# State-space scan block, then a mixed-filter spectral block, over an image batch

A Trainium2 kernel in Tile, and a series of changes to it. Each change is traced through the code, then its result is given.

`block0` walks each image in chunks of T = 512 positions: projections and a short convolution on the Tensor engine, activations and exponentials on the Activation engine, recurrences as `tensor_tensor_scan` on the Vector engine, and products split between the Vector engine and GpSimd. Every step is a closure filed in `todo` under a slot number and a phase, and `tc.manual_schedule()` issues them slot by slot in the listed phase order. A chunk's recurrences take NP = 16 slots, one pair of scans per slot, while other chunks are prepared and finished alongside. PSUM is shared by two `pp` tiles, one `y`, one `pt` and two two-bank `da` tiles, so each new tile depends on the readers of an older one; Tile adds the waits. `finish` normalises an image and derives its filter weights, and `block1` applies the mixed filter through transforms written as matmuls. The check's batch has at least three images of 32 chunks each.

## The inputs

The reference program's inputs, by name, type and shape:

~~~text
x: float32 [4, 128, 128, 128]
L0_conv_mlp_w1: float32 [256, 128]
L0_conv_mlp_b1: float32 [256]
L0_conv_mlp_w2: float32 [128, 256]
L0_conv_mlp_b2: float32 [128]
L0_conv_in_proj_w: float32 [512, 128]
L0_conv_conv_w: float32 [256, 1, 4]
L0_conv_conv_b: float32 [256]
L0_conv_x_proj_w: float32 [40, 256]
L0_conv_dt_proj_w: float32 [256, 8]
L0_conv_dt_proj_b: float32 [256]
L0_conv_A_log: float32 [256, 16]
L0_conv_D: float32 [256]
L0_conv_out_proj_w: float32 [128, 256]
L0_conv_gn_w: float32 [128]
L0_conv_gn_b: float32 [128]
L1_conv_gn_gamma: float32 [256]
L1_conv_gn_beta: float32 [256]
L1_conv_agg_w: float32 [128, 256]
L1_conv_agg_b: float32 [128]
L1_conv_wg_w: float32 [4, 128]
L1_conv_wg_b: float32 [4]
L1_conv_filt_w: float32 [4, 128, 128, 65, 2]
L1_conv_residual_weight: float32 []
~~~

## The kernel

This version passes the check below.

~~~python
from collections import defaultdict
from contextlib import ExitStack
from functools import partial
from types import SimpleNamespace
import concourse.bass as bass
import concourse.tile as tile
from concourse import mybir
from concourse._compat import with_exitstack
F32 = mybir.dt.float32
AF = mybir.ActivationFunctionType
ALU = mybir.AluOpType
AX = mybir.AxisListType
PSUM = bass.MemoryType.PSUM
DRAM = bass.MemoryType.DRAM
P = 128
T = 512
DG = 32
SQ = 4
NP = 16
CC = 8
EPS = 1e-5
@with_exitstack
def kernel_body(ctx: ExitStack, tc: tile.TileContext, a: dict, out: bass.AP):
    nc = tc.nc
    x = a["x"]
    B, C, H, W = x.shape
    L = H * W
    NCH = L // T
    DI = a["mlp_w1T"].shape[1]
    NH = DI // P
    NS = (a["x_wT"].shape[1] - a["dt_wT"].shape[0]) // 2
    NG = NS // SQ
    ND = P // DG
    R = a["dt_wT"].shape[0]
    NX = R + 2 * NS
    KC = a["conv_wT"].shape[0]
    HALO = KC - 1
    WF = W // 2 + 1
    NF = a["wg_wT"].shape[1]
    cpool = ctx.enter_context(tc.tile_pool(name="const", bufs=1))
    dpool = ctx.enter_context(tc.tile_pool(name="dram", bufs=1, space=DRAM))
    loads = [0]
    def const(name, shape, src):
        t = cpool.tile(shape, F32, tag=name, name=name)
        eng = (nc.sync, nc.scalar)[loads[0] % 2]
        loads[0] += 1
        eng.dma_start(out=t, in_=src)
        return t
    def col(name):
        n = a[name].shape[0] // P
        return const(name, [P, n], a[name].rearrange("(j p) -> p j", p=P))
    w1 = const("w1", [P, DI], a["mlp_w1T"])
    b1 = col("mlp_b1")
    w2 = const("w2", [P, NH, C], a["mlp_w2T"].rearrange("(j p) c -> p j c", p=P))
    b2 = col("mlp_b2")
    win = const("win", [P, 2 * DI], a["in_wT"])
    cb = col("conv_b")
    wx = const("wx", [P, NH, NX], a["x_wT"].rearrange("(j p) r -> p j r", p=P))
    wdt = const("wdt", [R, DI], a["dt_wT"])
    bdt = col("dt_b")
    alog = const("alog", [P, NH * NG * ND], a["alog_q"])
    sel = const("sel", [P, DG], a["c_sel"])
    dvec = col("D")
    wo = const("wo", [P, NH, C], a["out_wT"].rearrange("(j p) c -> p j c", p=P))
    gnw = col("gn_w")
    gnb = col("gn_b")
    ident = const("ident", [P, P], a["c_ident"])
    g0 = const("g0", [P, P], a["c_g0"])
    g1 = const("g1", [P, P], a["c_g1"])
    gam = col("gn_gamma")
    bet = col("gn_beta")
    wagg = const("wagg", [P, 2, C], a["agg_wT"].rearrange("(j p) o -> p j o", p=P))
    bagg = col("agg_b")
    wwg = const("wwg", [P, NF], a["wg_wT"])
    bwg = const("bwg", [P, NF], a["wg_b"].partition_broadcast(P))
    resw = const("resw", [P, 1], a["residual_weight"].partition_broadcast(P))
    eps = cpool.tile([P, 1], F32, tag="eps", name="eps")
    nc.vector.memset(eps, EPS)
    ones = cpool.tile([P, P], F32, tag="ones", name="ones")
    nc.vector.memset(ones, 1.0)
    amat = cpool.tile([P, NH * NG * ND], F32, tag="amat", name="amat")
    nc.scalar.activation(amat, alog, AF.Exp)
    nc.vector.tensor_scalar_mul(amat, amat, -1.0)
    diag = cpool.tile([P, NH, P], F32, tag="diag", name="diag")
    for j in range(NH):
        nc.vector.tensor_scalar_mul(diag[:, j, :], ident, dvec[:, j : j + 1])
    wck = cpool.tile([P, KC, DI], F32, tag="wck", name="wck")
    with tc.tile_pool(name="taps", bufs=1) as taps:
        cwb = taps.tile([P, KC, DI], F32, tag="cwb", name="cwb")
        nc.sync.dma_start(out=cwb, in_=a["conv_wT"].partition_broadcast(P))
        for t in range(KC):
            nc.vector.tensor_mul(wck[:, t, :], win[:, 0:DI], cwb[:, t, :])
    weff0 = cpool.tile([P, C], F32, tag="weff0", name="weff0")
    nc.vector.tensor_scalar_mul(weff0, wagg[:, 0, :], gam[:, 0:1])
    nc.vector.scalar_tensor_tensor(weff0, wagg[:, 1, :], gam[:, 1:2], weff0, ALU.mult, ALU.add)
    bias0 = cpool.tile([P, 1], F32, tag="bias0", name="bias0")
    wts = [cpool.tile([P, NF], F32, tag=f"wts{b}", name=f"wts{b}") for b in range(B)]
    x1 = [dpool.tile([C, H, W], F32, tag=f"x1_{b}", name=f"x1_{b}") for b in range(B)]
    x1flat = [t.rearrange("c h w -> c (h w)") for t in x1]
    xflat = x.rearrange("b c h w -> b c (h w)")
    shared = SimpleNamespace(**{k: v for k, v in locals().items() if k not in ("ctx", "tc")})
    block0(tc, shared)
    block1(tc, shared)
def block0(tc, s):
    nc, B, NCH, NH, NS, NG, ND, R, NX, KC, HALO, C, L, NF, DI = (
        s.nc, s.B, s.NCH, s.NH, s.NS, s.NG, s.ND, s.R, s.NX, s.KC, s.HALO, s.C, s.L, s.NF, s.DI,
    )
    NT = T // P
    with ExitStack() as ctx:
        def pool(name, bufs, **kw):
            return ctx.enter_context(tc.tile_pool(name=name, bufs=bufs, **kw))
        p1 = pool("p1", 1)
        p2 = pool("p2", 2)
        hpool = pool("hb", 4)
        tiny = pool("tiny", 2)
        dbc = pool("dbc", 2, space=DRAM)
        dob = pool("dob", 2, space=DRAM)
        psp = pool("psp", 2, space=PSUM)
        psy = pool("psy", 1, space=PSUM)
        pst = pool("pst", 1, space=PSUM)
        psd = pool("psd", 2, space=PSUM)
        def psum(n):
            return psp.tile([P, T], F32, tag="pp", name=f"pp_{n}")
        pb0 = psum("bias0")
        for j in range(2):
            nc.tensor.matmul(pb0[:, 0:1], s.wagg[:, j, :], s.bet[:, j : j + 1], start=j == 0, stop=j == 1)
        nc.vector.tensor_add(s.bias0, pb0[:, 0:1], s.bagg)
        st = {}
        stats = {}
        outs = {}
        def replicated(ap):
            return ap.rearrange("d (o t) -> o d t", o=1).to_broadcast([SQ, DG, T])
        def pre(k):
            b, i = divmod(k, NCH)
            d = st[k] = {}
            ps = {}
            def load():
                xt = d["xt"] = p1.tile([P, T], F32, tag="xt", name=f"xt_{k}")
                nc.sync.dma_start(out=xt, in_=s.xflat[b, :, i * T : (i + 1) * T])
            def h1_mm():
                for j in range(NH):
                    ps["h", j] = psum(f"h1_{k}_{j}")
                    nc.tensor.matmul(ps["h", j], s.w1[:, j * P : (j + 1) * P], d["xt"], start=True, stop=True)
            def h1_act():
                d["h1"] = p1.tile([P, NH, T], F32, tag="h1", name=f"h1_{k}")
                for j in range(NH):
                    nc.scalar.activation(d["h1"][:, j, :], ps["h", j], AF.Relu, bias=s.b1[:, j : j + 1])
            def xm_mm():
                ps["xm"] = psum(f"xm_{k}")
                for j in range(NH):
                    nc.tensor.matmul(ps["xm"], s.w2[:, j, :], d["h1"][:, j, :], start=j == 0, stop=j == NH - 1)
            def xm_act():
                xm = d["xm"] = p2.tile([P, HALO + T], F32, tag="xm", name=f"xm_{k}")
                if i == 0:
                    nc.vector.memset(xm[:, 0:HALO], 0.0)
                else:
                    nc.scalar.copy(xm[:, 0:HALO], st[k - 1]["xm"][:, T : T + HALO])
                nc.scalar.activation(xm[:, HALO:], ps["xm"], AF.Identity, bias=s.b2)
            def z_mm():
                for j in range(NH):
                    ps["z", j] = psum(f"z_{k}_{j}")
                    w = s.win[:, DI + j * P : DI + (j + 1) * P]
                    nc.tensor.matmul(ps["z", j], w, d["xm"][:, HALO:], start=True, stop=True)
            def z_act():
                d["zs"] = p2.tile([P, NH, T], F32, tag="zs", name=f"zs_{k}", bufs=3)
                for j in range(NH):
                    nc.scalar.copy(d["zs"][:, j, :], ps["z", j])
            def cv_mm(j):
                ps["cv", j] = psum(f"cv_{k}_{j}")
                for t in range(KC):
                    w = s.wck[:, t, j * P : (j + 1) * P]
                    nc.tensor.matmul(ps["cv", j], w, d["xm"][:, t : t + T], start=t == 0, stop=t == KC - 1)
            def silu_act():
                u = d["u"] = p2.tile([P, NH, T], F32, tag="u", name=f"u_{k}")
                for j in range(NH):
                    nc.scalar.activation(u[:, j, :], ps["cv", j], AF.Silu, bias=s.cb[:, j : j + 1])
                nc.scalar.activation(d["zs"], d["zs"], AF.Silu)
            def xd_mm():
                ps["xd"] = psum(f"xd_{k}")
                for j in range(NH):
                    nc.tensor.matmul(
                        ps["xd"][0:NX, :], s.wx[:, j, :], d["u"][:, j, :], start=j == 0, stop=j == NH - 1
                    )
            def xd_act():
                xd = d["xd"] = p2.tile([NX, T], F32, tag="xd", name=f"xd_{k}")
                nc.scalar.copy(xd, ps["xd"][0:NX, :])
                bc = d["bc"] = dbc.tile([2, NS, T], F32, tag="bc", name=f"bc_{k}")
                nc.sync.dma_start(out=bc.rearrange("q s t -> (q s) t"), in_=xd[R:NX, :])
            def bc_load():
                for q, tag in enumerate("BC"):
                    t = d[tag] = p2.tile([P, NG - 1 + q, T], F32, tag=f"r{tag}", name=f"r{tag}_{k}")
                    for g in range(1 - q, NG):
                        rows = d["bc"][q, g * SQ : (g + 1) * SQ, :].rearrange("s (o t) -> s o t", o=1)
                        nc.sync.dma_start(out=t[:, g - 1 + q, :], in_=rows.to_broadcast([SQ, DG, T]))
            def dt_mm():
                for j in range(NH):
                    ps["dt", j] = psum(f"dt_{k}_{j}")
                    nc.tensor.matmul(
                        ps["dt", j], s.wdt[:, j * P : (j + 1) * P], d["xd"][0:R, :], start=True, stop=True
                    )
            def dt_act():
                delta = d["dn"] = p1.tile([P, NH, T], F32, tag="delta", name=f"delta_{k}")
                d["dd"] = dbc.tile([2, DI, T], F32, tag="dd", name=f"dd_{k}")
                for j in range(NH):
                    nc.scalar.activation(delta[:, j, :], ps["dt", j], AF.Softplus, bias=s.bdt[:, j : j + 1])
                for j in range(NH):
                    nc.sync.dma_start(out=d["dd"][0, j * P : (j + 1) * P, :], in_=delta[:, j, :])
            def xd_turn():
                ps["xt"] = turned(f"xdt_{k}")
                for t in range(NT):
                    nc.tensor.transpose(ps["xt"][:, t, 0:NX], d["xd"][:, t * P : (t + 1) * P], s.ident[0:NX, 0:NX])
            def xd_turn_act():
                d["xdt"] = p1.tile([P, NT, NX], F32, tag="xdt", name=f"xdt_{k}")
                nc.scalar.copy(d["xdt"], ps["xt"][:, :, 0:NX])
            def du_turn(h):
                ps["dut"] = turned(f"dut_{k}_{h}")
                for t in range(2):
                    for j in range(NH):
                        at = (2 * h + t) * P
                        nc.tensor.transpose(
                            ps["dut"][:, 2 * t + j, :], d["dn"][:, j, at : at + P], s.ident
                        )
            def bt_act(h, n0, n1):
                if h == n0 == 0:
                    d["bt"] = p2.tile([P, NT, NH * ND, SQ, DG], F32, tag="bt", name=f"bt_{k}")
                for n in range(n0, n1):
                    t, q = divmod(n, SQ)
                    src = ps["dut"][:, 2 * t : 2 * t + 2, :].rearrange("p j (g d) -> p (j g) d", d=DG)
                    nc.scalar.activation(
                        d["bt"][:, 2 * h + t, :, q, :], src, AF.Copy, scale=d["xdt"][:, 2 * h + t, R + q : R + q + 1]
                    )
            def du_pool(j):
                du = d["dn"][:, j, :]
                nc.gpsimd.tensor_tensor(du, du, d["u"][:, j, :], ALU.mult)
                nc.sync.dma_start(out=d["dd"][1, j * P : (j + 1) * P, :], in_=du)
            def rep_load(j):
                for q, tag in enumerate(("delta", "du")):
                    t = d[tag, j] = p2.tile([P, ND, T], F32, tag=f"r{tag}", name=f"r{tag}_{k}_{j}")
                    for g in range(ND):
                        r = j * P + g * DG
                        nc.sync.dma_start(out=t[:, g, :], in_=replicated(d["dd"][q, r : r + DG, :]))
            return [
                (-9, "pe", load), (-7, "pe", h1_mm), (-6, "act", h1_act), (-5, "pe", xm_mm), (-4, "act", xm_act),
                (-3, "pe", z_mm), (-2, "act", z_act), (-1, "pe", partial(cv_mm, 0)), (0, "pe", partial(cv_mm, 1)),
                (2, "act", silu_act), (3, "pe", xd_mm), (4, "act", xd_act), (5, "pe", dt_mm), (5, "pe", xd_turn),
                (5, "act", bc_load), (6, "act", dt_act), (7, "act", xd_turn_act), (7, "pool", partial(du_pool, 0)),
                (7, "pool", partial(du_pool, 1)), (8, "turn", partial(du_turn, 0)), (9, "act", partial(rep_load, 0)),
                (8, "pool", partial(bt_act, 0, 0, 3)), (9, "act", partial(bt_act, 0, 3, 4)),
                (10, "act", partial(bt_act, 0, 4, 7)), (11, "act", partial(bt_act, 0, 7, 8)),
                (12, "turn", partial(du_turn, 1)), (12, "act", partial(bt_act, 1, 0, 3)),
                (13, "act", partial(bt_act, 1, 3, 4)), (14, "act", partial(bt_act, 1, 4, 8)),
                (16, "pe", partial(rep_load, 1)),
            ]
        def turned(n):
            return pst.tile([P, NT, P], F32, tag="pt", name=f"pt_{n}")
        def place(r, p):
            return (p - r) % ND
        def dbu(u):
            k, r = divmod(u, NH * NG)
            j, r = divmod(r, NG)
            d = st[k]
            hb = d["hb", j, r] = hpool.tile([P, ND, T], F32, tag="hb", name=f"hb_{k}_{j}_{r}")
            p = 1
            while p < NG:
                m = place(r, p)
                n = min(NG - p, ND - m)
                nc.gpsimd.tensor_tensor(
                    hb[:, p : p + n, :], d["du", j][:, m : m + n, :], d["B"][:, p - 1 : p - 1 + n, :], ALU.mult
                )
                p += n
        def pair(n):
            k, r = divmod(n, NP)
            u, p = divmod(r, ND // 2)
            j, r = divmod(u, NG)
            return k, j, r, 2 * p
        def dbu_turn(n):
            k, j, r, p = pair(n)
            d = st[k]
            ps = d["ps", j, r, p] = psd.tile([P, 2, T], F32, tag="da", name=f"ps_{k}_{j}_{r}_{p}")
            if p == 0:
                for t in range(NT):
                    src = d["bt"][:, t, j * ND + place(r, 0), :, :].rearrange("p s d -> p (s d)")
                    nc.tensor.transpose(ps[:, 0, t * P : (t + 1) * P], src, s.ident)
        def exps(n):
            k, j, r, p = pair(n)
            d = st[k]
            for q in range(2):
                m = place(r, p + q)
                if p + q:
                    da = d["ps", j, r, p][:, q, :]
                else:
                    da = d["da0"] = p2.tile([P, T], F32, tag="da", name=f"da_{k}_{j}_{r}")
                c = (j * NG + p + q) * ND + m
                nc.scalar.activation(da, d["delta", j][:, m, :], AF.Exp, scale=s.amat[:, c : c + 1])
        def scans(n):
            k, j, r, p = pair(n)
            d = st[k]
            hb = d["hb", j, r][:, p : p + 2, :]
            ps = d.pop(("ps", j, r, p))
            dve = p > 0 and not (k % 2 and j == 1 and r == 2)
            last = d["last", j, r, p] = tiny.tile([P, 2], F32, tag=f"st{j}_{r}_{p}", name=f"st_{k}_{j}_{r}_{p}")
            h = ps if dve else p2.tile([P, 2, T], F32, tag="h", name=f"h_{k}_{j}_{r}_{p}")
            for q in range(2):
                da, b = (ps, hb[:, q, :]) if p + q else (d.pop("da0"), ps[:, q, :])
                da = da[:, q, :] if p + q else da
                init = 0.0 if k % NCH == 0 else st[k - 1]["last", j, r, p][:, q : q + 1]
                nc.vector.tensor_tensor_scan(h[:, q, :], da, b, init, ALU.mult, ALU.add)
            eng = nc.vector if dve else nc.gpsimd
            eng.tensor_tensor(hb, h, d["C"][:, p : p + 2, :], ALU.mult)
            nc.scalar.copy(last, h[:, :, T - 1])
        def sums(u):
            k, r = divmod(u, NH * NG)
            j, r = divmod(r, NG)
            d = st[k]
            if r == 0:
                y = d["y", j] = psy.tile([P, T], F32, tag="y", name=f"y_{k}_{j}")
                nc.tensor.matmul(y, s.diag[:, j, :], d["u"][:, j, :], start=True, stop=False)
            y = d["y", j]
            for p in range(ND):
                m = place(r, p)
                nc.tensor.matmul(
                    y[m * DG : (m + 1) * DG, :], s.sel, d["hb", j, r][:, p, :], start=False, stop=r == NG - 1
                )
        def post(k):
            b, i = divmod(k, NCH)
            d = st[k]
            def gate(j):
                nc.vector.tensor_mul(d["zs"][:, j, :], d["zs"][:, j, :], d["y", j])
            def o_mm():
                d["po"] = psum(f"o_{k}")
                for j in range(NH):
                    nc.tensor.matmul(d["po"], s.wo[:, j, :], d["zs"][:, j, :], start=j == 0, stop=j == NH - 1)
            def o_act():
                if i == 0:
                    stats[b] = tiny.tile([P, NCH, 6], F32, tag="stats", name=f"stats_{b}")
                    outs[b] = dob.tile([C, L], F32, tag="ob", name=f"ob_{b}")
                d["o"] = p2.tile([P, T], F32, tag="o", name=f"o_{k}", bufs=3)
                nc.scalar.copy(d["o"], d["po"])
                nc.sync.dma_start(out=outs[b][:, i * T : (i + 1) * T], in_=d["o"])
            def o_stats():
                nc.vector.bn_stats(stats[b][:, i, :], d["o"])
                st.pop(k - 1, None)
            return [
                (26, "gate", partial(gate, 0)), (34, "gate", partial(gate, 1)), (36, "pe", o_mm), (36, "act", o_act),
                (50, "dve", o_stats),
            ]
        def group_norm(b, mat, which, stat, at, then):
            g = {}
            def small(n, m=1):
                g[n] = tiny.tile([P, m], F32, tag=n, name=f"{n}_{which}_{b}")
                return g[n]
            def aggregate():
                nc.vector.bn_aggr(small("mv", 2), stat().rearrange("p n q -> p (n q)"))
            def mean_mm():
                ps = g["ps"] = psum(f"gm_{which}_{b}")
                nc.tensor.matmul(ps[:, 0:1], mat, g["mv"][:, 0:1], start=True, stop=True)
            def spread_act():
                mv = g["mv"]
                nc.scalar.copy(small("mean"), g["ps"][:, 0:1])
                q = small("q")
                nc.scalar.activation(q, mv[:, 0:1], AF.Square, scale=-1.0, bias=g["mean"])
                nc.scalar.activation(q, q, AF.Identity, bias=mv[:, 1:2])
            def var_mm():
                ps = g["ps"] = psum(f"gv_{which}_{b}")
                nc.tensor.matmul(ps[:, 0:1], mat, g["q"], start=True, stop=True)
            def root_act():
                nc.scalar.activation(small("rstd"), g["ps"][:, 0:1], AF.Sqrt, bias=s.eps)
            def invert():
                nc.vector.reciprocal(g["rstd"], g["rstd"])
                then(g["mean"], g["rstd"])
            return [
                (at, "dve", aggregate), (at, "end", mean_mm), (at + 1, "act", spread_act), (at + 3, "pe", var_mm),
                (at + 3, "act", root_act), (at + 3, "dve", invert),
            ]
        def finish(b):
            g = {}
            def start(mean, rstd):
                for n in ("scale", "bias"):
                    g[n] = tiny.tile([P, 1], F32, tag=n, name=f"{n}_{b}")
                nc.scalar.activation(g["scale"], s.gnw, AF.Identity, scale=rstd)
                nc.scalar.activation(g["bias"], mean, AF.Identity, scale=g["scale"])
                nc.scalar.activation(g["bias"], g["bias"], AF.Identity, scale=-1.0, bias=s.gnb)
                g["stat"] = tiny.tile([P, NCH, 6], F32, tag="stats1", name=f"stats1_{b}")
            def norm_load(i):
                xr = g["x", i] = p2.tile([P, T], F32, tag="xr", name=f"xr_{b}_{i}")
                o = g["o", i] = p2.tile([P, T], F32, tag="o", name=f"of_{b}_{i}", bufs=3)
                nc.sync.dma_start(out=xr, in_=s.xflat[b, :, i * T : (i + 1) * T])
                nc.sync.dma_start(out=o, in_=outs[b][:, i * T : (i + 1) * T])
            def norm_act(i):
                nc.scalar.activation(g["o", i], g["o", i], AF.Silu, bias=g["bias"], scale=g["scale"])
            def norm_mm(i):
                g["px", i] = psum(f"xr_{b}_{i}")
                nc.tensor.matmul(g["px", i], s.ident, g.pop(("x", i)), start=True, stop=True)
            def norm_dve(i):
                o = g.pop(("o", i))
                nc.vector.tensor_add(o, o, g.pop(("px", i)))
                nc.vector.bn_stats(g["stat"][:, i, :], o)
                nc.sync.dma_start(out=s.x1flat[b][:, i * T : (i + 1) * T], in_=o)
            def middle(mean, rstd):
                g["mean"] = mean
                g["weff"] = tiny.tile([P, C], F32, tag="weff", name=f"weff_{b}")
                nc.scalar.activation(g["weff"], s.weff0, AF.Identity, scale=rstd)
                g["acc"] = tiny.tile([P, NCH], F32, tag="acc", name=f"acc_{b}")
            def bias_mm():
                g["ps"] = psum(f"bv_{b}")
                nc.tensor.matmul(g["ps"][:, 0:1], g["weff"], g["mean"], start=True, stop=True)
            def bias_act():
                g["bv"] = tiny.tile([P, 1], F32, tag="bv", name=f"bv_{b}")
                nc.scalar.activation(g["bv"], g["ps"][:, 0:1], AF.Identity, scale=-1.0, bias=s.bias0)
            def agg_load(i):
                x1 = g["x1", i] = p2.tile([P, T], F32, tag="xr", name=f"x1_{b}_{i}")
                nc.sync.dma_start(out=x1, in_=s.x1flat[b][:, i * T : (i + 1) * T])
            def agg_mm(i):
                ps = g["pa", i] = psum(f"agg_{b}_{i}")
                nc.tensor.matmul(ps, g["weff"], g.pop(("x1", i)), start=True, stop=True)
            def agg_act(i):
                ps = g.pop(("pa", i))
                nc.scalar.activation(ps, ps, AF.Relu, bias=g["bv"], accum_out=g["acc"][:, i : i + 1])
            def pool_dve():
                g["pooled"] = tiny.tile([P, 1], F32, tag="pooled", name=f"pooled_{b}")
                nc.vector.reduce_sum(g["pooled"], g["acc"], axis=AX.X)
            def pool_act():
                g["pbc"] = tiny.tile([P, P], F32, tag="pbc", name=f"pbc_{b}")
                nc.scalar.activation(g["pbc"], s.ones, AF.Identity, scale=g["pooled"])
            def logits_mm():
                g["ps"] = psum(f"lg_{b}")
                nc.tensor.matmul(g["ps"][:, 0:NF], g["pbc"], s.wwg, start=True, stop=True)
            def logits_dve():
                lg = g["lg"] = tiny.tile([P, NF], F32, tag="lg", name=f"lg_{b}")
                mx = g["mx"] = tiny.tile([P, 1], F32, tag="mx", name=f"mx_{b}")
                nc.vector.scalar_tensor_tensor(lg, g["ps"][:, 0:NF], 1.0 / L, s.bwg, ALU.mult, ALU.add)
                nc.vector.reduce_max(mx, lg, axis=AX.X)
            def softmax_act():
                mx, lg = g["mx"], g["lg"]
                nc.scalar.mul(mx, mx, -1.0)
                total = g["total"] = tiny.tile([P, 1], F32, tag="total", name=f"total_{b}")
                nc.scalar.activation(lg, lg, AF.Exp, bias=mx, accum_out=total)
            def softmax_dve():
                nc.vector.reciprocal(g["total"], g["total"])
            def weights_act():
                nc.scalar.activation(s.wts[b], g["lg"], AF.Identity, scale=g["total"])
            todo = group_norm(b, s.g0, 0, lambda: stats[b], NP + 7, start)
            for i in range(NCH):
                c = (2 + i // 2) * NP
                r = i % 2
                todo += [
                    (c - 3 + r, "pe", partial(norm_load, i)), (c + 2, "act", partial(norm_act, i)),
                    (c + 7, "pe", partial(norm_mm, i)), (c + 8, "gate", partial(norm_dve, i)),
                ]
            c += NP
            todo += group_norm(b, s.g1, 1, lambda: g["stat"], c - 8, middle)
            todo += [(c - 4, "pe", bias_mm), (c - 4, "act", bias_act)]
            for i in range(NCH):
                todo += [
                    (c + 4, "dve", partial(agg_load, i)), (c + 7, "pe", partial(agg_mm, i)),
                    (c + 8, "act", partial(agg_act, i)),
                ]
                c += NP * (i % 2)
            return todo + [
                (c, "dve", pool_dve), (c + 1, "act", pool_act), (c + 4, "pe", logits_mm), (c + 4, "dve", logits_dve),
                (c + 5, "act", softmax_act), (c + 6, "dve", softmax_dve), (c + 7, "act", weights_act),
            ]
        n_chunks = B * NCH
        todo = defaultdict(list)
        for k in range(n_chunks):
            for at, phase, f in pre(k) + post(k):
                todo[at + (k - 1) * NP, phase].append(f)
        for b in range(B):
            for at, phase, f in finish(b):
                todo[at + (b + 1) * NCH * NP, phase].append(f)
        for n in range(n_chunks * NP):
            todo[n - 1, "exps"].append(partial(exps, n))
            todo[n - 1, "turn"].append(partial(dbu_turn, n))
            todo[n, "scans"].append(partial(scans, n))
            if n % 2 == 0:
                todo[n - 2, "dbu"].append(partial(dbu, n // 2))
            else:
                todo[n + 2, "sums"].append(partial(sums, n // 2))
        slots = [n for n, _ in todo]
        with tc.manual_schedule():
            for n in range(min(slots), max(slots) + 1):
                for phase in ("turn", "sums", "pe", "exps", "act", "pool", "dbu", "gate", "scans", "dve", "end"):
                    for f in todo[n, phase]:
                        f()
def block1(tc, s):
    nc, B, C, H, W, WF, NF = s.nc, s.B, s.C, s.H, s.W, s.WF, s.NF
    filt = s.a["filt_w"].rearrange("f c h w q -> h f c (w q)")
    with ExitStack() as ctx:
        def pool(name, bufs, **kw):
            return ctx.enter_context(tc.tile_pool(name=name, bufs=bufs, **kw))
        p1 = pool("fc", 1)
        p2 = pool("f2", 2)
        p3 = pool("f3", 3)
        psa = pool("psa", 2, space=PSUM)
        psx = pool("psx", 2, space=PSUM)
        psz = pool("psz", 2, space=PSUM)
        pso = pool("pso", 2, space=PSUM)
        def const(name, shape):
            t = p1.tile(shape, F32, tag=name, name=name)
            nc.sync.dma_start(out=t, in_=s.a[name])
            return t
        fh = const("c_fh", [H, 2 * H])
        fwr = const("c_fwr", [W, 2 * WF])
        fwi = const("c_fwi", [W, 2 * WF])
        ihc = const("c_ihc", [H, H])
        ihs = const("c_ihs", [H, H])
        iw = const("c_iw", [W, W])
        def load(c0):
            ft = p2.tile([H, NF, CC, 2 * WF], F32, tag="ft", name=f"ft_{c0}")
            for f in range(NF):
                nc.sync.dma_start(out=ft[:, f], in_=filt[:, f, c0 : c0 + CC, :])
            return ft
        def load_x(c0, b):
            xt = p3.tile([H, CC, W], F32, tag="xt1", name=f"xt1_{c0}_{b}", bufs=4)
            nc.sync.dma_start(out=xt, in_=s.x1[b][c0 : c0 + CC].rearrange("c h w -> h c w"))
            return xt
        def forward(c0, b, ft, xt):
            n = f"{c0}_{b}"
            wb = p2.tile([H, CC, 2 * WF], F32, tag="wb", name=f"wb_{n}")
            nc.vector.tensor_scalar_mul(wb, ft[:, 0], s.wts[b][0:H, 0:1])
            for f in range(1, NF):
                nc.vector.scalar_tensor_tensor(wb, ft[:, f], s.wts[b][0:H, f : f + 1], wb, ALU.mult, ALU.add)
            xs = p2.tile([H, CC, 2, WF], F32, tag="xs", name=f"xs_{n}")
            for m in range(0, CC, 2):
                pa = psa.tile([W, 2, 2 * H], F32, tag="pa", name=f"pa_{n}_{m}")
                for q in range(2):
                    nc.tensor.matmul(pa[:, q, :], xt[:, m + q, :], fh, start=True, stop=True)
                sa = p3.tile([W, 2, 2 * H], F32, tag="sa", name=f"sa_{n}_{m}")
                nc.scalar.copy(sa, pa)
                px = psx.tile([H, 2, 2 * WF], F32, tag="px", name=f"px_{n}_{m}")
                for q in range(2):
                    nc.tensor.matmul(px[:, q, :], sa[:, q, 0:H], fwr, start=True, stop=False)
                    nc.tensor.matmul(px[:, q, :], sa[:, q, H:], fwi, start=False, stop=True)
                nc.scalar.copy(xs[:, m : m + 2].rearrange("h c q k -> h c (q k)"), px)
            return wb, xs
        def multiply(c0, b, wb, xs):
            n = f"{c0}_{b}"
            def t(tag, k=WF):
                return p2.tile([H, CC, k], F32, tag=tag, name=f"{tag}_{n}")
            wv = wb.rearrange("h c (k q) -> h c k q", q=2)
            wre, wim = wv[:, :, :, 0], wv[:, :, :, 1]
            sq = p2.tile([H, CC, 2, WF], F32, tag="sq", name=f"sq_{n}")
            nc.scalar.activation(sq, xs, AF.Square)
            re, im = t("re"), t("im")
            nc.gpsimd.tensor_tensor(re, sq[:, :, 0, :], sq[:, :, 1, :], ALU.subtract)
            nc.vector.scalar_tensor_tensor(im, xs[:, :, 0, :], 2.0, xs[:, :, 1, :], ALU.mult, ALU.mult)
            rr, ii, ri, ir = t("rr"), t("ii"), t("ri"), t("ir")
            nc.gpsimd.tensor_tensor(rr, re, wre, ALU.mult)
            nc.vector.tensor_tensor(ii, im, wim, ALU.mult)
            nc.gpsimd.tensor_tensor(ri, re, wim, ALU.mult)
            nc.vector.tensor_tensor(ir, im, wre, ALU.mult)
            y1, y2 = t("y1", W), t("y2", W)
            nc.vector.tensor_tensor(y1[:, :, 0:WF], rr, ii, ALU.subtract)
            nc.gpsimd.tensor_tensor(y1[:, :, WF:], ri[:, :, 1 : WF - 1], ir[:, :, 1 : WF - 1], ALU.add)
            nc.vector.tensor_tensor(y2[:, :, 0:WF], ri, ir, ALU.add)
            nc.gpsimd.tensor_tensor(y2[:, :, WF:], ii[:, :, 1 : WF - 1], rr[:, :, 1 : WF - 1], ALU.subtract)
            return y1, y2
        def inverse(c0, b, xt, y1, y2):
            n = f"{c0}_{b}"
            ot = p2.tile([H, CC, W], F32, tag="ot", name=f"ot_{n}")
            for m in range(0, CC, 4):
                pz = psz.tile([W, 4, H], F32, tag="pz", name=f"pz_{n}_{m}")
                for q in range(4):
                    nc.tensor.matmul(pz[:, q, :], y1[:, m + q, :], ihc, start=True, stop=False)
                    nc.tensor.matmul(pz[:, q, :], y2[:, m + q, :], ihs, start=False, stop=True)
                sz = p3.tile([W, 4, H], F32, tag="sz", name=f"sz_{n}_{m}")
                nc.scalar.copy(sz, pz)
                po = pso.tile([H, 4, W], F32, tag="po", name=f"po_{n}_{m}")
                for q in range(4):
                    nc.tensor.matmul(po[:, q, :], sz[:, q, :], iw, start=True, stop=True)
                nc.vector.scalar_tensor_tensor(
                    ot[:, m : m + 4], xt[:, m : m + 4], s.resw[0:H], po, ALU.mult, ALU.add
                )
            nc.sync.dma_start(out=s.out[b, c0 : c0 + CC].rearrange("c h w -> h c w"), in_=ot)
        units = [(c0, b) for c0 in range(0, C, CC) for b in range(B)]
        fts = {0: load(0)}
        xts = {units[0]: load_x(*units[0])}
        spectra = {}
        for n in range(len(units) + 1):
            if n + 1 < len(units):
                c0, b = units[n + 1]
                if c0 not in fts:
                    fts[c0] = load(c0)
                xts[c0, b] = load_x(c0, b)
            if n < len(units):
                c0, b = units[n]
                spectra[c0, b] = forward(c0, b, fts[c0], xts[c0, b])
            if n:
                u = units[n - 1]
                y1, y2 = multiply(*u, *spectra.pop(u))
                inverse(*u, xts.pop(u), y1, y2)
def _layout(inputs):
    import numpy as np
    v = {k: np.asarray(x) for k, x in inputs.items()}
    p0 = {k[len("L0_conv_"):]: x for k, x in v.items() if k.startswith("L0_conv_")}
    p1 = {k[len("L1_conv_"):]: x for k, x in v.items() if k.startswith("L1_conv_")}
    _, C, H, W = v["x"].shape
    out = {
        "x": v["x"],
        "mlp_w1T": p0["mlp_w1"].T,
        "mlp_w2T": p0["mlp_w2"].T,
        "in_wT": p0["in_proj_w"].T,
        "conv_wT": p0["conv_w"][:, 0, :].T,
        "alog_q": p0["A_log"].reshape(2, 4, 32, 4, 4).transpose(4, 2, 0, 3, 1).reshape(128, 32),
        "x_wT": p0["x_proj_w"].T,
        "dt_wT": p0["dt_proj_w"].T,
        "dt_b": p0["dt_proj_b"],
        "out_wT": p0["out_proj_w"].T,
        "agg_wT": p1["agg_w"].T,
        "wg_wT": p1["wg_w"].T,
        "residual_weight": p1["residual_weight"].reshape(1),
    }
    for k in ("mlp_b1", "mlp_b2", "conv_b", "D", "gn_w", "gn_b"):
        out[k] = p0[k]
    for k in ("gn_gamma", "gn_beta", "agg_b", "wg_b", "filt_w"):
        out[k] = p1[k]
    def groups(n):
        g = np.arange(C) // (C // n)
        return (g[:, None] == g[None, :]) * (n / C)
    def angle(n, rows, cols):
        return 2 * np.pi * ((np.asarray(rows)[:, None] * np.asarray(cols)[None, :]) % n) / n
    h, w, k = np.arange(H), np.arange(W), np.arange(W // 2 + 1)
    ah, aw, ai = angle(H, h, h), angle(W, w, k), angle(W, k, w)
    twice = np.where((k == 0) | (k == W // 2), 1.0, 2.0)[:, None]
    consts = {
        "c_ident": np.eye(C),
        "c_sel": np.tile(np.eye(32), (4, 1)),
        "c_g0": groups(4),
        "c_g1": groups(16),
        "c_fh": np.concatenate([np.cos(ah), -np.sin(ah)], 1) / np.sqrt(H),
        "c_fwr": np.concatenate([np.cos(aw), -np.sin(aw)], 1) / np.sqrt(W),
        "c_fwi": np.concatenate([np.sin(aw), np.cos(aw)], 1) / np.sqrt(W),
        "c_ihc": np.cos(ah) / np.sqrt(H),
        "c_ihs": -np.sin(ah) / np.sqrt(H),
        "c_iw": np.concatenate([twice * np.cos(ai), -2.0 * np.sin(ai[1:-1])], 0) / np.sqrt(W),
    }
    out |= {k: np.asarray(x, np.float32) for k, x in consts.items()}
    return {k: np.ascontiguousarray(x) for k, x in out.items()}
def kernel(**inputs):
    import numpy as _np
    import concourse.bacc as _bacc
    from concourse.bass_utils import run_bass_kernel_spmd as _run
    nc = _bacc.Bacc("TRN2", target_bir_lowering=False, num_devices=1)
    arrays, args = {}, {}
    for name, v in _layout(inputs).items():
        arrays[f"in_{name}"] = v
        args[name] = nc.dram_tensor(f"in_{name}", v.shape, mybir.dt.from_np(v.dtype), kind="ExternalInput").ap()
    shape = arrays["in_x"].shape
    out = nc.dram_tensor("out_0", shape, F32, kind="ExternalOutput").ap()
    with tile.TileContext(nc) as tc:
        kernel_body(tc, args, out)
    r = _run(nc, [arrays], core_ids=[0])
    return _np.asarray(r.results[0]["out_0"])
~~~

## The check

Each version is built for the chip and then run in the instruction-level simulator with its race detector on. The run must end, and the outputs must be finite and agree with the reference within bounds. A version can fail by a data race (a PSUM bank conflict among them), a semaphore race, a deadlock, NaN or inf, wrong values, a read of memory that it has not written, or a refusal by the build. The simulator fills memory that was never written with NaN and refuses most reads of bytes that still belong to an earlier tile. Tile gives a tile its slot at its first write; tiles of one tag take their slots in the order in which the code first writes them, while other ready work may be reordered; a deadlock over slots is found when the kernel is built.

## Change 1, to the kernel above

~~~diff
--- before.py
+++ after.py
@@ -118,7 +118,7 @@
         psp = pool("psp", 2, space=PSUM)
         psy = pool("psy", 1, space=PSUM)
         pst = pool("pst", 1, space=PSUM)
-        psd = pool("psd", 2, space=PSUM)
+        psd = pool("psd", 1, space=PSUM)
         def psum(n):
             return psp.tile([P, T], F32, tag="pp", name=f"pp_{n}")
         pb0 = psum("bias0")
@@ -129,7 +129,7 @@
         stats = {}
         outs = {}
         def replicated(ap):
-            return ap.rearrange("d (o t) -> o d t", o=1).to_broadcast([SQ, DG, T])
+            return ap.rearrange("d (o t) -> d o t", o=1).to_broadcast([DG, SQ, T])
         def pre(k):
             b, i = divmod(k, NCH)
             d = st[k] = {}
~~~

The change gives the `psd` pool one buffer in place of two and makes `replicated` put the channel axis outside the `SQ` broadcast axis instead of inside it. Two things are to be checked: whether every reader of one pair's `da` tile can run before the next pair's first write needs its slot, and whether `rdelta` and `rdu` share the partition order of `rB`, `amat` and `sel`.

`dbu_turn` and `exps` of pair n are filed at slot n - 1 and `scans` at slot n; inside a slot, "turn" and "exps" precede "scans". Pair 0's `da` tile is last touched by Vector scans, so pair 1 gets the slot. Pair 1 has p = 2: `dve` is true, `h` is the `da` tile, and `nc.scalar.copy(last, h[:, :, T - 1])` reads it in slot 1.

Slot 1 opens with pair 2's transposes, which need the one `da` slot, held by pair 1. Pair 2's exponential for q = 1 writes the same unplaced tile and waits on the Activation engine. That queue is strict FIFO by the Trainium skill's PSUM page, so pair 1's copy stands behind it. The slot is not free until that copy has run: one slot, two live tiles, and nothing moves.

`rB`, `amat` and `sel` put state s and channel d on partition 32 * s + d; `replicated` now gives 4 * d + s. This second fault spoils values only, and the deadlock is met first, when the kernel is built.

Verdict: it deadlocks.

Result: the version deadlocked.

~~~text
DeadlockException: Deadlock detected!
Tile ps_0_0_1_0_350 (needed by I-351, InstMatmult from kernel.py::283) is waiting for a slot of tag 'da' of pool 'psd' (bufs=1); all of that tag's slots are held by ps_0_0_0_2_324.
If the tiles on a line above must be live at the same time, raise bufs= for their tag or give some of them another tag.
  line 650, in kernel: with tile.TileContext(nc) as tc:
~~~

## Change 2, to the kernel above

~~~diff
--- before.py
+++ after.py
@@ -242,14 +242,14 @@
             return [
                 (-9, "pe", load), (-7, "pe", h1_mm), (-6, "act", h1_act), (-5, "pe", xm_mm), (-4, "act", xm_act),
                 (-3, "pe", z_mm), (-2, "act", z_act), (-1, "pe", partial(cv_mm, 0)), (0, "pe", partial(cv_mm, 1)),
-                (2, "act", silu_act), (3, "pe", xd_mm), (4, "act", xd_act), (5, "pe", dt_mm), (5, "pe", xd_turn),
-                (5, "act", bc_load), (6, "act", dt_act), (7, "act", xd_turn_act), (7, "pool", partial(du_pool, 0)),
-                (7, "pool", partial(du_pool, 1)), (8, "turn", partial(du_turn, 0)), (9, "act", partial(rep_load, 0)),
-                (8, "pool", partial(bt_act, 0, 0, 3)), (9, "act", partial(bt_act, 0, 3, 4)),
-                (10, "act", partial(bt_act, 0, 4, 7)), (11, "act", partial(bt_act, 0, 7, 8)),
-                (12, "turn", partial(du_turn, 1)), (12, "act", partial(bt_act, 1, 0, 3)),
-                (13, "act", partial(bt_act, 1, 3, 4)), (14, "act", partial(bt_act, 1, 4, 8)),
-                (16, "pe", partial(rep_load, 1)),
+                (2, "act", silu_act), (3, "pe", xd_mm), (4, "act", xd_act), (5, "pe", dt_mm), (5, "act", bc_load),
+                (6, "act", dt_act), (7, "pool", partial(du_pool, 0)), (8, "pool", partial(du_pool, 1)),
+                (9, "act", partial(rep_load, 0)), (16, "pe", partial(rep_load, 1)),
+                (5, "pe", xd_turn), (5, "act", xd_turn_act), (9, "pe", partial(du_turn, 0)),
+                (9, "act", partial(bt_act, 0, 0, 2)), (10, "act", partial(bt_act, 0, 2, 4)),
+                (11, "act", partial(bt_act, 0, 4, 8)), (12, "pe", partial(du_turn, 1)),
+                (12, "act", partial(bt_act, 1, 0, 2)), (13, "act", partial(bt_act, 1, 2, 6)),
+                (14, "act", partial(bt_act, 1, 6, 8)),
             ]
         def turned(n):
             return pst.tile([P, NT, P], F32, tag="pt", name=f"pt_{n}")
@@ -479,7 +479,7 @@
         slots = [n for n, _ in todo]
         with tc.manual_schedule():
             for n in range(min(slots), max(slots) + 1):
-                for phase in ("turn", "sums", "pe", "exps", "act", "pool", "dbu", "gate", "scans", "dve", "end"):
+                for phase in ("sums", "turn", "pe", "exps", "act", "pool", "dbu", "gate", "scans", "dve", "end"):
                     for f in todo[n, phase]:
                         f()
 def block1(tc, s):
~~~

The change moves `xd_turn_act`, `du_pool(1)`, `du_turn` and the `bt_act` pieces to other slots or phases, and issues the "sums" phase before "turn". Two things are to be checked: whether both `du_pool` products are in `d["dn"]` before `du_turn` reads it, and whether each tile in the single `pt` slot has had its last reader issued before the next transpose needs that slot.

Counting slots from a chunk's `(k - 1) * NP`, `du_pool(0)` is issued in slot 7 and `du_pool(1)` in slot 8, each overwriting its half of `d["dn"]`. `du_turn(0)` and `du_turn(1)` follow in slots 9 and 12. Tile orders these reads after the earlier writes, so both halves hold products.

The `pt` slot has three tenants per chunk. `xd_turn` and its reader `xd_turn_act` are in slot 5, "pe" before "act". `du_turn(0)` fills it in slot 9, and pieces 0-2, 2-4 and 4-8 read it in slots 9 to 11. `du_turn(1)` fills it in slot 12, and pieces 0-2, 2-6 and 6-8 finish in slot 14; the next claim is slot 21. Each claim follows its predecessor's last reader.

"sums" waits on `hb` products issued two and three slots earlier and on a `gate` one slot earlier, never on transposes behind it. `mean_mm` can wait in slot 7 for `pp` tiles that `agg_act` frees in slot 8; only `exps`, which reads no transpose, is queued ahead there. In slot 9 `todo` lists `du_turn(0)` ahead of the next chunk's `h1_mm`, so the pieces of slots 9 to 11 wait for no transpose behind a `pp` claim of those slots.

Verdict: it passes the check.

Result: the version passed the check.

## Change 3, on top of change 2

~~~diff
--- before.py
+++ after.py
@@ -341,7 +341,7 @@
                 nc.vector.bn_stats(stats[b][:, i, :], d["o"])
                 st.pop(k - 1, None)
             return [
-                (26, "gate", partial(gate, 0)), (34, "gate", partial(gate, 1)), (36, "pe", o_mm), (36, "act", o_act),
+                (26, "gate", partial(gate, 0)), (34, "gate", partial(gate, 1)), (35, "pe", o_mm), (36, "act", o_act),
                 (50, "dve", o_stats),
             ]
         def group_norm(b, mat, which, stat, at, then):
~~~

The change issues `o_mm` one slot earlier, at 35 instead of 36, and leaves `o_act` at 36. Two things are to be checked: whether both `gate` calls have written `d["zs"]` from finished `y` sums before `o_mm` reads it, and whether the two `pp` slots, now taken by `o_mm` ahead of `xd_mm`, are always freed by instructions not queued behind a waiting one.

For chunk k the last `sums` into its two `y` tiles are issued in slots 16k + 9 and 16k + 17. `gate(0)` follows in 16k + 10 and `gate(1)` in 16k + 18, and `o_mm` stands in 16k + 19 "pe". Tile orders each `gate` after its sums and `o_mm` after both writes of `d["zs"]`.

In slot 16k + 19 `o_mm` takes one `pp` slot and chunk k + 2's `xd_mm` the other. Their former holders, the two `cv` tiles, are read by `silu_act` in 16k + 18. `o_act` and `xd_act` come in 16k + 20 "act", before `dt_mm` claims two in 16k + 21. `logits_mm` may claim a third tile in 16k + 20 "pe" and wait, but `o_act` and `xd_act` need only matmuls ahead of it.

`mean_mm` can also wait behind the last `agg_mm` pair. `agg_act` frees it one slot later, with only `exps` ahead in that slot, since `bt_act` pieces start in slot 9 in the version it starts from.

Verdict: it passes the check.

Result: the version passed the check.

## Change 4, to the kernel above

~~~diff
--- before.py
+++ after.py
@@ -243,9 +243,9 @@
                 (-9, "pe", load), (-7, "pe", h1_mm), (-6, "act", h1_act), (-5, "pe", xm_mm), (-4, "act", xm_act),
                 (-3, "pe", z_mm), (-2, "act", z_act), (-1, "pe", partial(cv_mm, 0)), (0, "pe", partial(cv_mm, 1)),
                 (2, "act", silu_act), (3, "pe", xd_mm), (4, "act", xd_act), (5, "pe", dt_mm), (5, "pe", xd_turn),
-                (5, "act", bc_load), (6, "act", dt_act), (7, "act", xd_turn_act), (7, "pool", partial(du_pool, 0)),
+                (5, "act", bc_load), (6, "act", dt_act), (5, "act", xd_turn_act), (7, "pool", partial(du_pool, 0)),
                 (7, "pool", partial(du_pool, 1)), (8, "turn", partial(du_turn, 0)), (9, "act", partial(rep_load, 0)),
-                (8, "pool", partial(bt_act, 0, 0, 3)), (9, "act", partial(bt_act, 0, 3, 4)),
+                (8, "act", partial(bt_act, 0, 0, 3)), (9, "act", partial(bt_act, 0, 3, 4)),
                 (10, "act", partial(bt_act, 0, 4, 7)), (11, "act", partial(bt_act, 0, 7, 8)),
                 (12, "turn", partial(du_turn, 1)), (12, "act", partial(bt_act, 1, 0, 3)),
                 (13, "act", partial(bt_act, 1, 3, 4)), (14, "act", partial(bt_act, 1, 4, 8)),
~~~

The change moves `xd_turn_act` from slot 7 to slot 5 and the first `bt_act` piece from the "pool" to the "act" phase of slot 8. Two things are to be checked: whether `xd_turn` has issued all its transposes into `ps["xt"]` before `xd_turn_act` copies them, and whether `du_turn(0)` has filled `ps["dut"]` ahead of the moved `bt_act` piece.

`xd_turn` issues its NT = 4 transposes in slot 5 "pe", and `xd_turn_act` copies the tile in slot 5 "act", a later phase; Tile makes the copy wait for all four. `du_turn(0)` is in slot 8 "turn", ahead of the moved piece in slot 8 "act". The code order is right at both places, but the piece must still wait for those transposes to run.

The Tensor engine may already be held. `agg_mm` of image 0's last two chunks fills both `pp` slots in slot (2 * NCH + 1) * NP + 7 for even NCH, and image 1's `mean_mm` claims a `pp` slot in the same slot's "end". Only `agg_act`, in the next slot's "act", frees one.

With three or more images that next slot is slot 8 of chunk 2 * NCH + 2, and `pre` entries are listed before `finish` entries. So the piece is queued ahead of `agg_act` on a strict FIFO queue (the Trainium skill's PSUM page). The piece needs `du_turn(0)`, which is behind `mean_mm`, which needs `agg_act`, which is behind the piece.

Verdict: it deadlocks.

Result: the version deadlocked.

~~~text
DeadlockException: Deadlock detected!
Tile pp_gm_0_1_24517 (needed by I-24518, InstMatmult from kernel.py::356) is waiting for a slot of tag 'pp' of pool 'psp' (bufs=2); all of that tag's slots are held by pp_agg_0_30_24499, pp_agg_0_31_24501.
Tile rdelta_66_1_24726 (needed by I-24727, InstDMACopy from kernel.py::241) is waiting for a slot of tag 'rdelta' of pool 'p2' (bufs=2); all of that tag's slots are held by rdelta_65_1_24324, rdelta_66_0_24562.
If the tiles on a line above must be live at the same time, raise bufs= for their tag or give some of them another tag.
  line 650, in kernel: with tile.TileContext(nc) as tc:
~~~
